# A change to a kernel

A Trainium2 kernel in raw Bass. Each change is traced through the code before it is run; then its result is given, and at the end why.

## The inputs

From the reference program:

~~~python
kernel_name = 'mk_adaln_ffn_d1_seqx_r8_30df48'
_drawn_inputs = setup_inputs
def setup_inputs(seed: int=0):
    np.random.seed(seed)
    _w = jnp.asarray
    def _rec_inputs():
        import jax
        import jax.numpy as jnp
        _rk = jax.random.key(seed)
        x = -7.109e-05 + 0.9999 * jax.random.normal(jax.random.fold_in(_rk, 1), (8, 128, 512), jnp.float32)
        _lenS = 128 - jax.random.randint(jax.random.fold_in(_rk, 7), (8,), 0, max(1, 128 // 4) + 1, jnp.int32)
        _lenS2 = 128 - jax.random.randint(jax.random.fold_in(_rk, 8), (8,), 0, max(1, 128 // 4) + 1, jnp.int32)
        itok_B_0_15 = jax.random.randint(jax.random.fold_in(_rk, 11), (8,), 0, 16, jnp.int32)
        return (x, itok_B_0_15)
    x, itok_B_0_15 = _rec_inputs()
    def _L0_cond_setup():
        import jax, jax.numpy as jnp
        import numpy as np
        SCALING = 16.0 / 16
        key = jax.random.key(seed)
        k1, k2, k3, k4, k5 = jax.random.split(key, 5)
        B, S, D_IN, D_OUT, R, N_ADPT = (8, 256, 512, 512, 16, 16)
        x = jax.random.normal(k1, (B, S, D_IN), dtype=jnp.float32)
        adapter_indices = jax.random.randint(k2, (B,), 0, N_ADPT, dtype=jnp.int32)
        W = jax.random.normal(k3, (D_IN, D_OUT), dtype=jnp.float32) * 0.02
        lora_A = jax.random.normal(k4, (N_ADPT, D_IN, R), dtype=jnp.float32) * 0.02
        lora_B = jax.random.normal(k5, (N_ADPT, R, D_OUT), dtype=jnp.float32) * 0.02
        return {'x': x, 'adapter_indices': adapter_indices, 'W': W, 'lora_A': lora_A, 'lora_B': lora_B}
    _L0_cond_all = _L0_cond_setup()
    _L0_cond_in = {k: v for k, v in _L0_cond_all.items() if k in ('W', 'lora_A', 'lora_B')}
    del _L0_cond_all
    def _L0_ffn_setup():
        import jax, jax.numpy as jnp
        import numpy as np
        BATCH, TOK, DIM, OUT = (4, 256, 512, 512)
        E, R, TOP_K = (8, 16, 2)
        SCALING = 16.0 / R
        key = jax.random.key(seed)
        ks = jax.random.split(key, 6)
        return {'x': jax.random.normal(ks[0], (BATCH, TOK, DIM), dtype=jnp.float32), 'W_base': jax.random.normal(ks[1], (OUT, DIM), dtype=jnp.float32) / np.sqrt(DIM), 'b_base': jax.random.normal(ks[2], (OUT,), dtype=jnp.float32) * 0.01, 'W_gate': jax.random.normal(ks[3], (E, DIM), dtype=jnp.float32) * 0.01, 'A': jax.random.normal(ks[4], (E, R, DIM), dtype=jnp.float32) / np.sqrt(DIM), 'B': jax.random.normal(ks[5], (OUT, OUT // OUT * R * 0 + R), dtype=jnp.float32)[None].repeat(E, 0) * 0.0 + jax.random.normal(ks[5], (E, OUT, R), dtype=jnp.float32) * 0.02}
    _L0_ffn_all = _L0_ffn_setup()
    _L0_ffn_in = {k: v for k, v in _L0_ffn_all.items() if k in ('W_base', 'b_base', 'W_gate', 'A', 'B')}
    del _L0_ffn_all
    return {'x': x, 'itok_B_0_15': itok_B_0_15, 'L0_cond_W': _L0_cond_in['W'], 'L0_cond_lora_A': _L0_cond_in['lora_A'], 'L0_cond_lora_B': _L0_cond_in['lora_B'], 'L0_ffn_W_base': _L0_ffn_in['W_base'], 'L0_ffn_b_base': _L0_ffn_in['b_base'], 'L0_ffn_W_gate': _L0_ffn_in['W_gate'], 'L0_ffn_A': _L0_ffn_in['A'], 'L0_ffn_B': _L0_ffn_in['B']}
def setup_inputs(seed=0):
    import zlib
    import numpy as np
    out = dict(_drawn_inputs(seed))
    spreads = {}
    factors = {'L0_ffn_b_base': 6.242, 'L0_ffn_W_gate': 7.537}
    for name, (base, spread) in spreads.items():
        noise = np.random.default_rng([zlib.crc32(name.encode()), seed]).standard_normal(out[name].shape)
        drawn = base * np.exp(spread * noise) if base else spread * noise
        out[name] = jnp.asarray(drawn.astype(out[name].dtype))
    for name, factor in factors.items():
        out[name] = (out[name] * factor).astype(out[name].dtype)
    return out
~~~

## The kernel

This version passes the check below. Parts that the changes do not touch are left out, as marked.

~~~python
from contextlib import ExitStack
import concourse.bass as bass
from concourse import mybir
F32 = mybir.dt.float32
F32R = mybir.dt.float32r
U32 = mybir.dt.uint32
ALU = mybir.AluOpType
ACT = mybir.ActivationFunctionType
P = 128
NT = 8
D = 512
KC = D // P
R = 16
NA = 16
E = 8
ER = E * R
GH = E + ER
WIDE = GH + D
HALF = D // 2
LEFT = GH + HALF
OWN = R + LEFT
TOP = 2
PAIRS = NT // 2
SEVEN = (2, 3)
X5, X3, C01, C23, X4 = range(5)
SUM1, SUM6, SUM7 = range(3)
Q = 64
ONES = 3 * R
ROWS = ONES + 2
COLS = Q + ROWS
FIRST = D - P
UNSPLIT = KC - 1
WARM_UPS = 24
X_EARLY = 4
DMA = 16
def adaln_ffn_kernel(nc, x_t, itok, fold_in, lora, ffn_b, bias, out):
    ctx = ExitStack()
    with ctx:
        def sb(name, shape, dt=F32):
            return ctx.enter_context(nc.sbuf_tensor(name, shape, dt))
        def sem(name):
            return ctx.enter_context(nc.semaphore(name))
        w_raw = sb("w_raw", [P, KC, D + WIDE])
        lora_raw = sb("lora_raw", [P, NT + 1, 2 * KC * R])
        x_raw = sb("x_raw", [P, NT, KC, P])
# ... lines 46 to 48 left out
        wt_lo = sb("wt_lo", [P, KC, D], F32R)
        wg_hi = sb("wg_hi", [P, KC, WIDE], F32R)
        wg_lo = sb("wg_lo", [P, KC, WIDE], F32R)
        lb_hi = sb("lb_hi", [P, KC, 2, PAIRS, R], F32R)
        lb_lo = sb("lb_lo", [P, KC, 2, PAIRS, R], F32R)
        x_hi = sb("x_hi", [P, NT, KC, P], F32R)
        x_lo = sb("x_lo", [P, NT, KC, P], F32R)
        ffn_b_hi = sb("ffn_b_hi", [P, D], F32R)
        ffn_b_lo = sb("ffn_b_lo", [P, D], F32R)
        bias_hi = sb("bias_hi", [1, D], F32R)
        bias_lo = sb("bias_lo", [1, D], F32R)
        c_hi = sb("c_hi", [P, 5, 2, OWN + R], F32R)
        c_lo = sb("c_lo", [P, 5, 2, OWN + R], F32R)
        cl_hi = c_hi[:, C01:C23 + 1].rearrange("p w c n -> p (w c) n")
        cl_lo = c_lo[:, C01:C23 + 1].rearrange("p w c n -> p (w c) n")
        cr_hi = sb("cr_hi", [P, 2, HALF], F32R)
        cr_lo = sb("cr_lo", [P, 2, HALF], F32R)
        cs_hi = sb("cs_hi", [P, 3, 2, HALF], F32R)
        cs_lo = sb("cs_lo", [P, 3, 2, HALF], F32R)
        bw_hi = sb("bw_hi", [P, WIDE], F32R)
        bw_lo = sb("bw_lo", [P, WIDE], F32R)
        bw_rows = sb("bw_rows", [P, 2, PAIRS, WIDE], F32R)
        xa_rows = sb("xa_rows", [P, 2, P])
        xa_t = sb("xa_t", [P, 2, P], F32R)
        top_val = sb("top_val", [P, 2, 8])
        top_idx = sb("top_idx", [P, 2, 8], U32)
        top_prob = sb("top_prob", [P, 2, TOP])
        onehot = sb("onehot", [P, 2, TOP, E])
        weighted = sb("weighted", [P, 2, TOP, E])
        route = sb("route", [P, 2, E])
        hw = sb("hw", [P, 2, ER])
        hw_hi = sb("hw_hi", [P, 2, P], F32R)
        hw_lo = sb("hw_lo", [P, 2, P], F32R)
        la_diff = sb("la_diff", [P, 2, 2, R])
        table_warm = sb("table_warm", [P, 1])
        ident = sb("ident", [P, P])
        expert_id = sb("expert_id", [P, E])
        def part(flat, at, *shape):
            size = 1
            for n in shape:
                size *= n
            letters = "abc"[:len(shape)]
            return flat[:, at:at + size].rearrange(f"p ({' '.join(letters)}) -> p {' '.join(letters)}",
                                                   **dict(zip(letters, shape)))
# ... lines 93 to 101 left out
        bank = [ctx.enter_context(nc.psum_tensor(f"bank{i}", [P, 512], F32)) for i in range(8)]
# ... lines 103 to 111 left out
        lora_loaded, ffn_b_loaded, bias_loaded = sem("lora_loaded"), sem("ffn_b_loaded"), sem("bias_loaded")
        ident_zero, ident_ready, const_ready = (
            sem("ident_zero"), sem("ident_ready"), sem("const_ready"))
        w_hi_done, w_lo_done = sem("w_hi_done"), sem("w_lo_done")
        gh0_hi_done, gh0_lo_done = sem("gh0_hi_done"), sem("gh0_lo_done")
        lb_hi_done, lb_lo_done = sem("lb_hi_done"), sem("lb_lo_done")
        x_hi_done, x_lo_done = sem("x_hi_done"), sem("x_lo_done")
        ffn_b_hi_done, ffn_b_lo_done = sem("ffn_b_hi_done"), sem("ffn_b_lo_done")
        bias_hi_done, bias_lo_done = sem("bias_hi_done"), sem("bias_lo_done")
        c01_raw_done, b22_raw_done = sem("c01_raw_done"), sem("b22_raw_done")
        x5_hi_gh_moved, x5_lo_gh_moved = sem("x5_hi_gh_moved"), sem("x5_lo_gh_moved")
        x4_summed, x4_hi_done, x4_lo_done = sem("x4_summed"), sem("x4_hi_done"), sem("x4_lo_done")
        x3_summed, x3_hi_done, x3_lo_done = sem("x3_summed"), sem("x3_hi_done"), sem("x3_lo_done")
        x3_gh_done = sem("x3_gh_done")
        cs_summed, cs_hi_done, cs_lo_done = sem("cs_summed"), sem("cs_hi_done"), sem("cs_lo_done")
        x_summed = [sem(f"x_summed{k}") for k in range(len(SEVEN))]
        x_mixed = [sem(f"x_mixed{k}") for k in range(len(SEVEN))]
        xd_hi_done, xd_lo_done = sem("xd_hi_done"), sem("xd_lo_done")
        la_diff_done = sem("la_diff_done")
        m5_done, m4_done, m1_done = sem("m5_done"), sem("m4_done"), sem("m1_done")
        m5_copied, m4_copied, right_a_copied = sem("m5_copied"), sem("m4_copied"), sem("right_a_copied")
        e_done, z_done, u1_done, u2_done = sem("e_done"), sem("z_done"), sem("u1_done"), sem("u2_done")
        last_right_done = sem("last_right_done")
        cl_summed, cl_plus_i, cl_hi_done, cl_lo_done = sem("cl_summed"), sem("cl_plus_i"), sem("cl_hi_done"), sem("cl_lo_done")
        cr_summed, cr_plus_i, cr_hi_done, cr_lo_done = sem("cr_summed"), sem("cr_plus_i"), sem("cr_hi_done"), sem("cr_lo_done")
        bw_summed, bw_hi_done, bw_lo_done = sem("bw_summed"), sem("bw_hi_done"), sem("bw_lo_done")
        even_zeros, odd_zeros = sem("even_zeros"), sem("odd_zeros")
        bw_loaded = [sem(f"bw_loaded{q}") for q in range(PAIRS)]
        bias_rows_loaded = sem("bias_rows_loaded")
        la_hi_done, la_lo_done = sem("la_hi_done"), sem("la_lo_done")
        left_done, xa_hi_done, xa_done, t1_done, xa_t_done = (
            sem("left_done"), sem("xa_hi_done"), sem("xa_done"), sem("t1_done"), sem("xa_t_done"))
        lg_done, lz_done, gate_step, top_done, prob_done, hw_done = (
            sem("lg_done"), sem("lz_done"), sem("gate_step"), sem("top_done"), sem("prob_done"), sem("hw_done"))
        t2_done, hw_hi_done, hw_lo_done = sem("t2_done"), sem("hw_hi_done"), sem("hw_lo_done")
        zl_done, zr_done, yl_done, yr_done, out_stored = (
            sem("zl_done"), sem("zr_done"), sem("yl_done"), sem("yr_done"), sem("out_stored"))
        def raw_wt(m):
            return w_raw[:, m, 0:D]
        def raw_gh(m):
            return w_raw[:, m, D:D + GH]
        def wg_cols(m):
            return slice(GH, WIDE) if m == 0 else slice(0, WIDE)
        def raw_wg(m):
            return w_raw[:, m, D:][:, wg_cols(m)]
        def lb(t, h):
            return t[:, :, h]
        def raw_lb(h):
            return lora_raw[:, 0:NT, KC * R:].rearrange("p (q h) (c r) -> p h c q r", h=2, c=KC)[:, h]
        def raw_la(t):
            return lora_raw[:, t, 0:KC * R].rearrange("p (c r) -> p c r", c=KC)
        def own_cols(t):
            return slice(0, OWN) if t % 2 == 0 else slice(R, R + OWN)
        def a_cols(t):
            return slice(0, R) if t % 2 == 0 else slice(OWN, OWN + R)
        def left(t):
            return left_bank[t % 4]
        def right(t):
            return right_bank[t % 2][:, 0:HALF]
        def quarters(x, q):
            return x[:, 2 * q:2 * q + 2].rearrange("p t (h c) n -> p (t h) (c n)", h=2)
        def xd(x, q):
            return quarters(x, SEVEN.index(q))[:, 0:3]
        def xd_chunk(x, q, which, c):
            return xd(x, q)[:, which, c * P:(c + 1) * P]
        def xd_free(q):
            return 2 * SEVEN.index(q) + 1
        def mix(q):
            return part(x_flat, 2 * q * D, 3, HALF)
        def la_slot(q):
            return slice(0, R) if q % 2 == 0 else slice(OWN, OWN + R)
        def la_own(q):
            return own_cols(q)
        def fold_right(i):
            return bank[4 + i // 2][:, i % 2 * HALF:(i % 2 + 1) * HALF]
        GATE = slice(R, R + E)
        H = slice(R + E, R + GH)
        OUT_LEFT = slice(R + GH, OWN)
        LORA_LEFT = slice(R, OWN)
        A_RIGHT = slice(R, R + HALF)
        A_GH = slice(R + HALF, OWN)
        A_GATE = slice(R + HALF, R + HALF + E)
        A_H = slice(R + HALF + E, OWN)
        GH_COLS = slice(R, R + GH)
        M1_COLS = slice(HALF, 2 * HALF)
        def seven_a(t):
            return t // 2 in SEVEN and t % 2 == 0
        def gate_cols(t):
            return A_GATE if seven_a(t) else GATE
        def h_cols(t):
            return A_H if seven_a(t) else H
        def in_left_bank(t):
            return A_RIGHT if seven_a(t) else OUT_LEFT
        def y_of_left_bank(t):
            return slice(HALF, D) if seven_a(t) else slice(0, HALF)
        def y_of_right_bank(t):
            return slice(0, HALF) if seven_a(t) else slice(HALF, D)
        def sync_program(sp):
            sp.dma_start(w_raw[:, 0, 0:FIRST], fold_in[0, :, 0:FIRST]).then_inc(wa_loaded[0], DMA)
            sp.dma_start(w_raw[:, 0, D + GH:], fold_in[0, :, D + GH:]).then_inc(wb_loaded[0], DMA)
            for m in range(1, KC):
                sp.dma_start(w_raw[:, m, 0:D + GH], fold_in[m, :, 0:D + GH]).then_inc(wa_loaded[m], DMA)
                sp.dma_start(w_raw[:, m, D + GH:], fold_in[m, :, D + GH:]).then_inc(wb_loaded[m], DMA)
            def load_x(t):
                sp.dma_start(x_raw[:, t], x_t[t]).then_inc(x_loaded[t], DMA)
            load_x(0)
            load_x(1)
            sp.dma_start(ffn_b_raw[:], ffn_b).then_inc(ffn_b_loaded, DMA)
            sp.dma_start(bias_raw[:], bias).then_inc(bias_loaded, DMA)
            sp.wait_ge(lora_loaded, NT * DMA)
            for t in range(2, NT):
                load_x(t)
            def spread(part, n, q, loaded):
                for h in range(2):
                    sp.dma_start(bw_rows[h * Q + n * R:h * Q + (n + 1) * R, h, q, :].bitcast(F32),
                                 part[h * Q + q * R:h * Q + (q + 1) * R, :].bitcast(F32)).then_inc(loaded, DMA)
            sp.wait_ge(even_zeros, 1)
            sp.wait_ge(odd_zeros, 1)
            sp.wait_ge(bias_lo_done, 1)
            for h in range(2):
                for n, part_of_bias in enumerate((bias_hi, bias_lo)):
                    row = h * Q + ONES + n
                    for cols, of in ((slice(0, HALF), slice(HALF, D)), (slice(HALF + GH, WIDE), slice(0, HALF))):
                        sp.dma_start(bw_rows[row:row + 1, h, :, cols].bitcast(F32),
                                     part_of_bias[:, of].bitcast(F32).unsqueeze(1).broadcast_to([1, PAIRS, HALF])
                                     ).then_inc(bias_rows_loaded, DMA)
            sp.wait_ge(cl_hi_done, KC)
            sp.dma_start(c_hi[:, X5, :, A_GH].bitcast(F32), c_hi[:, C23, :, GH_COLS].bitcast(F32)).then_inc(x5_hi_gh_moved, DMA)
            sp.wait_ge(cl_lo_done, KC)
            sp.dma_start(c_lo[:, X5, :, A_GH].bitcast(F32), c_lo[:, C23, :, GH_COLS].bitcast(F32)).then_inc(x5_lo_gh_moved, DMA)
            sp.wait_ge(bw_hi_done, 2)
            spread(bw_hi, 0, 0, bw_loaded[0])
            spread(bw_hi, 2, 0, bw_loaded[0])
            sp.wait_ge(bw_lo_done, 2)
            spread(bw_lo, 1, 0, bw_loaded[0])
            for q in range(1, PAIRS):
                spread(bw_hi, 0, q, bw_loaded[q])
                spread(bw_hi, 2, q, bw_loaded[q])
                spread(bw_lo, 1, q, bw_loaded[q])
            for t in range(NT - 1):
                sp.wait_ge(yl_done, t + 1)
                if t == NT - 2:
                    sp.wait_ge(last_right_done, 1)
                else:
                    sp.wait_ge(yr_done, t + 1)
                sp.dma_start(out[t], y_out[:, t]).then_inc(out_stored, DMA)
            sp.wait_ge(last_right_done, 2)
            sp.dma_start(out[NT - 1, :, HALF:], y_out[:, NT - 1, HALF:]).then_inc(out_stored, DMA)
            sp.wait_ge(out_stored, (NT + 1) * DMA)
        def gpsimd_program(pool):
            _, adapters = nc.values_load_multi_w_load_instructions(
                itok[0:1, :], engines=[mybir.EngineType.Pool], min_val=0, max_val=NA - 1)
            for b in range(NT):
                pool.dma_start(lora_raw[:, b, :], lora[bass.ds(adapters[b], 1), :, :].rearrange("a p c -> (a p) c")).then_inc(lora_loaded, DMA)
            nc.gpsimd.memset(ident[:], 0.0).then_inc(ident_zero, 1)
            pool.wait_ge(ident_zero, 1)
            nc.gpsimd.affine_select(out=ident[:], in_=ident[:], compare_op=ALU.not_equal, fill=1.0, base=0,
                                    pattern=[[-1, P]], channel_multiplier=1).then_inc(ident_ready, 1)
            nc.gpsimd.iota(expert_id[:], pattern=[[1, E]], base=0, channel_multiplier=0,
                           allow_small_or_imprecise_dtypes=True).then_inc(const_ready, 1)
            nc.gpsimd.memset(xa_rows[:], 0.0).then_inc(const_ready, 1)
            pool.wait_ge(const_ready, 2)
            for h in range(2):
                nc.gpsimd.memset(xa_rows[:, :, h * Q + ONES:h * Q + ROWS], 1.0).then_inc(const_ready, 1)
            pool.wait_ge(const_ready, 4)
            nc.gpsimd.memset(bw_rows[:, 1].bitcast(F32), 0.0).then_inc(odd_zeros, 1)
            pool.wait_ge(odd_zeros, 1)
            pool.wait_ge(even_zeros, 1)
            def split_la(t):
                if t >= 2:
                    pool.wait_ge(left_done, t - 1)
                nc.gpsimd.tensor_copy(cl_hi[:, :, a_cols(t)], raw_la(t)).then_inc(la_hi_done, 1)
                pool.wait_ge(la_hi_done, t + 1)
                nc.gpsimd.tensor_tensor(cl_lo[:, :, a_cols(t)], raw_la(t), cl_hi[:, :, a_cols(t)].bitcast(F32),
                                        ALU.subtract).then_inc(la_lo_done, 1)
                pool.wait_ge(la_lo_done, t + 1)
            def sum_x(q):
                x, k = quarters(x_raw, q), SEVEN.index(q)
                pool.wait_ge(x_loaded[2 * q], DMA)
                pool.wait_ge(x_loaded[2 * q + 1], DMA)
                pool.wait_ge(x_lo_done, 2 * k + 2)
                nc.gpsimd.tensor_tensor(x_mix[k][:, SUM1], x[:, 0], x[:, 3], ALU.add).then_inc(x_mixed[k], 1)
                nc.gpsimd.tensor_tensor(x_mix[k][:, SUM6], x[:, 2], x[:, 0], ALU.subtract).then_inc(x_mixed[k], 1)
                nc.gpsimd.tensor_tensor(x_mix[k][:, SUM7], x[:, 1], x[:, 3], ALU.subtract).then_inc(x_mixed[k], 1)
            def sum_x_inner(q):
                x, k = quarters(x_raw, q), SEVEN.index(q)
                pool.wait_ge(x_mixed[k], 3)
                nc.gpsimd.tensor_tensor(x[:, 1:3], x[:, 1:3], x[:, 0:4:3], ALU.add).then_inc(x_summed[k], 1)
            def split_la_pair(q):
                a, b, k, slot = 2 * q, 2 * q + 1, SEVEN.index(q), la_slot(q)
# ... lines 302 to 305 left out
                outer = flat[:, first:first + 2 * (whole + 2 * R)].rearrange(
                    "p (w s) -> p w s", w=2)[:, :, 0:2 * R].rearrange("p w (c r) -> p w c r", c=2)
                pool.wait_ge(left_done, 2 * SEVEN[0] - 1 + q % 2)
                nc.gpsimd.tensor_tensor(la_diff[:], outer, inner, ALU.subtract).then_inc(la_diff_done, 1)
                nc.gpsimd.tensor_copy(c_hi[:, X5:C01 + 1:2, :, slot], inner).then_inc(la_hi_done, 1)
                pool.wait_ge(la_diff_done, k + 1)
                nc.gpsimd.tensor_copy(c_hi[:, X3:X4 + 1:3, :, slot], la_diff[:]).then_inc(la_hi_done, 1)
                pool.wait_ge(la_hi_done, a + 1)
                nc.gpsimd.tensor_tensor(c_lo[:, X5:C01 + 1:2, :, slot], inner, c_hi[:, X5:C01 + 1:2, :, slot].bitcast(F32),
                                        ALU.subtract).then_inc(la_lo_done, 1)
                pool.wait_ge(la_hi_done, b + 1)
                nc.gpsimd.tensor_tensor(c_lo[:, X3:X4 + 1:3, :, slot], la_diff[:], c_hi[:, X3:X4 + 1:3, :, slot].bitcast(F32),
                                        ALU.subtract).then_inc(la_lo_done, 1)
                pool.wait_ge(la_lo_done, b + 1)
            def sum_u2(q):
                k = SEVEN.index(q)
                pool.wait_ge(z_done, k + 1)
                pool.wait_ge(hw_done, 2 * q + 2)
                pool.wait_ge(u1_done, k + 1)
                nc.gpsimd.tensor_tensor(mix(q)[:, 2], mix(q)[:, 2], mix(q)[:, 0], ALU.add).then_inc(u2_done, 1)
            pool.wait_ge(lora_loaded, NT * DMA)
            split_la(0)
            split_la(1)
# ... lines 329 to 337 left out
        def scalar_program(act):
            act.dma_start(w_raw[:, 0, FIRST:D + GH], fold_in[0, :, FIRST:D + GH]).then_inc(w_first_loaded, DMA)
            nc.scalar.activation(table_warm[:], nc.const_aps.tensor(0.0, [P, 1], F32), ACT.Sigmoid)
            act.wait_ge(w_first_loaded, DMA)
            for m in range(KC):
# ... lines 343 to 347 left out
                else:
                    nc.scalar.copy(wg_hi[:, m, :], raw_wg(m)).then_inc(w_hi_done, 1)
            nc.scalar.copy(wg_hi[:, 0, 0:GH], raw_gh(0)).then_inc(gh0_hi_done, 1)
            def split_x(t):
                act.wait_ge(x_loaded[t], DMA)
                nc.scalar.copy(x_hi[:, t], x_raw[:, t]).then_inc(x_hi_done, 1)
# ... lines 354 to 362 left out
            def copy_c01_raw(i):
                act.wait_ge(cl_lo_done, i + 1)
                nc.scalar.copy(raw_c01[:, i], bank[i][:, 0:LEFT]).then_inc(c01_raw_done, 1)
            def copy_b22_raw():
                act.wait_ge(cr_lo_done, 2)
                nc.scalar.copy(raw_b22[:], bank[5][:].rearrange("p (c n) -> p c n", c=2)).then_inc(b22_raw_done, 1)
            for i in range(KC):
                act.wait_ge(cl_summed, i + 1)
                if i < 2:
                    act.wait_ge(cl_plus_i, i + 1)
                nc.scalar.copy(cl_hi[:, i, LORA_LEFT], bank[i][:, 0:LEFT]).then_inc(cl_hi_done, 1)
            act.wait_ge(cr_summed, 1)
            nc.scalar.copy(cr_hi[:].rearrange("p c n -> p (c n)"), bank[4][:]).then_inc(cr_hi_done, 1)
# ... lines 376 to 387 left out
            def split_x_outer(q):
                nc.scalar.copy(quarters(x_hi, q)[:, 0:4:3], quarters(x_raw, q)[:, 0:4:3]).then_inc(x_hi_done, 1)
            def split_x_inner(q):
                act.wait_ge(x_summed[SEVEN.index(q)], 1)
                nc.scalar.copy(quarters(x_hi, q)[:, 1:3], quarters(x_raw, q)[:, 1:3]).then_inc(x_hi_done, 1)
            def split_xd(q):
                act.wait_ge(x_mixed[SEVEN.index(q)], 3)
                act.wait_ge(lg_done, xd_free(q))
                nc.scalar.copy(xd(x_hi, q), x_mix[SEVEN.index(q)]).then_inc(xd_hi_done, 1)
            def split_cs(which, n):
                act.wait_ge(cs_summed, n)
                nc.scalar.copy(cs_hi[:, which], cs_raw[which]).then_inc(cs_hi_done, 1)
# ... lines 400 to 404 left out
            act.wait_ge(x4_summed, 2)
            nc.scalar.copy(c_hi[:, X4, :, LORA_LEFT], x4_raw).then_inc(x4_hi_done, 1)
            act.wait_ge(x4_hi_done, 1)
            nc.scalar.mul(c_hi[:, X3, :, A_GH], c_hi[:, X4, :, GH_COLS].bitcast(F32), -1.0).then_inc(x3_gh_done, 1)
            def copy_xa_t(q):
                act.wait_ge(t1_done, q + 1)
                if q >= 2:
                    act.wait_ge(lz_done, q - 1)
                nc.scalar.copy(xa_t[0:COLS, q % 2, :], t1_bank[0:COLS, 0:P]).then_inc(xa_t_done, 1)
            def prob_top(t):
                act.wait_ge(top_done, t + 1)
                for n in range(TOP):
                    nc.scalar.activation(top_prob[:, t % 2, n:n + 1], top_val[:, t % 2, 1 - n:2 - n], ACT.Sigmoid,
                                         bias=top_val[:, t % 2, n:n + 1], scale=-1.0).then_inc(prob_done, 1)
            def split_hw(t):
                act.wait_ge(t2_done, t + 1)
                if t >= 2:
                    act.wait_ge(zr_done, t - 1)
                nc.scalar.copy(hw_hi[:, t % 2, :], t2_bank[:, 0:P]).then_inc(hw_hi_done, 1)
            def copy_left(t):
                act.wait_ge(zl_done, t + 1)
                nc.scalar.copy(y_out[:, t, y_of_left_bank(t)], left(t)[:, in_left_bank(t)]).then_inc(yl_done, 1)
            def copy_right(t):
                act.wait_ge(zr_done, t + 1)
                nc.scalar.copy(y_out[:, t, y_of_right_bank(t)], right(t)).then_inc(yr_done, 1)
            def copy_m5(q):
                act.wait_ge(m5_done, SEVEN.index(q) + 1)
                act.wait_ge(x_lo_done, 2 * q + 2)
                nc.scalar.copy(mix(q)[:, 1], left(2 * q)[:, A_RIGHT]).then_inc(m5_copied, 1)
            def copy_m4(q):
                act.wait_ge(m4_done, SEVEN.index(q) + 1)
                nc.scalar.copy(mix(q)[:, 0], left(2 * q + 1)[:, OUT_LEFT]).then_inc(m4_copied, 1)
            def copy_right_a(q):
                act.wait_ge(xa_done, 2 * q + 1)
                nc.scalar.copy(mix(q)[:, 2], left(2 * q)[:, A_RIGHT]).then_inc(right_a_copied, 1)
            copy_xa_t(0)
            split_x_inner(2)
# ... lines 442 to 474 left out
            prob_top(5)
            copy_m5(3)
            copy_m4(3)
            split_hw(4)
            split_xd(3)
            copy_right_a(3)
            split_hw(5)
            copy_xa_t(3)
            prob_top(6)
            copy_left(4)
            copy_right(4)
            prob_top(7)
            copy_right(5)
            split_hw(6)
            copy_left(5)
            split_hw(7)
            copy_left(6)
            copy_left(7)
            act.wait_ge(yl_done, NT)
            act.dma_start(out[NT - 1, :, 0:HALF], y_out[:, NT - 1, 0:HALF]).then_inc(out_stored, DMA)
        def vector_program(dve):
            nc.vector.memset(bw_rows[:, 0].bitcast(F32), 0.0).then_inc(even_zeros, 1)
            def lo(out, raw, hi, done):
                nc.vector.tensor_tensor(out, raw, hi.bitcast(F32), ALU.subtract).then_inc(done, 1)
            dve.wait_ge(wb_loaded[0], DMA)
            nc.vector.tensor_copy(wg_hi[:, 0, GH:LEFT], w_raw[:, 0, D + GH:D + LEFT]).then_inc(wb_left_hi_done, 1)
            dve.wait_ge(wb_left_hi_done, 1)
            for m in range(KC):
                dve.wait_ge(w_hi_done, 2 * m + 1)
                lo(wt_lo[:, m, :], raw_wt(m), wt_hi[:, m, :], w_lo_done)
                dve.wait_ge(w_hi_done, 2 * m + 2)
                lo(wg_lo[:, m, wg_cols(m)], raw_wg(m), wg_hi[:, m, wg_cols(m)], w_lo_done)
            dve.wait_ge(gh0_hi_done, 1)
            lo(wg_lo[:, 0, 0:GH], raw_gh(0), wg_hi[:, 0, 0:GH], gh0_lo_done)
            def split_x(t):
                dve.wait_ge(x_hi_done, t + 1)
                lo(x_lo[:, t], x_raw[:, t], x_hi[:, t], x_lo_done)
            split_x(0)
            split_x(1)
            dve.wait_ge(bias_hi_done, 1)
            lo(bias_lo[:], bias_raw[:], bias_hi[:], bias_lo_done)
            for h in range(2):
                dve.wait_ge(lb_hi_done, h + 1)
# ... lines 518 to 520 left out
            def split_left(i):
                dve.wait_ge(cl_hi_done, i + 1)
                lo(cl_lo[:, i, LORA_LEFT], bank[i][:, 0:LEFT], cl_hi[:, i, LORA_LEFT], cl_lo_done)
            dve.wait_ge(ident_ready, 1)
            for i in range(2):
                dve.wait_ge(cl_summed, i + 1)
                diag = bank[i][:, GH + i * P:GH + (i + 1) * P]
                nc.vector.tensor_tensor(diag, diag, ident[:], ALU.add).then_inc(cl_plus_i, 1)
            for i in range(KC):
                split_left(i)
            dve.wait_ge(cr_summed, 2)
            for n in range(2):
                diag = bank[5][:, n * (HALF + P):n * (HALF + P) + P]
                add = nc.vector.tensor_tensor(diag, diag, ident[:], ALU.add)
            add.then_inc(cr_plus_i, 1)
            dve.wait_ge(cr_hi_done, 1)
# ... lines 537 to 540 left out
            b12, b22 = (bank[4 + n][:].rearrange("p (c n) -> p c n", c=2) for n in range(2))
            b11 = raw_c01[:, :, GH:]
            dve.wait_ge(b22_raw_done, 1)
            nc.vector.tensor_tensor(x3_raw, b12, raw_b22, ALU.subtract).then_inc(x3_summed, 1)
            dve.wait_ge(c01_raw_done, 2)
            nc.vector.tensor_tensor(cs_raw[SUM6], b12, b11, ALU.add).then_inc(cs_summed, 1)
            dve.wait_ge(bw_hi_done, 1)
            lo(bw_lo[:, HALF:], bwl_bank[:, 0:LEFT], bw_hi[:, HALF:], bw_lo_done)
            dve.wait_ge(bw_hi_done, 2)
            lo(bw_lo[:, 0:HALF], bwr_bank[:, 0:HALF], bw_hi[:, 0:HALF], bw_lo_done)
            nc.vector.tensor_tensor(cs_raw[SUM1], b22, b11, ALU.add).then_inc(cs_summed, 1)
            split_x(3)
            for n in (1, 0):
                nc.vector.tensor_tensor(x4_raw[:, n], bank[2 + n][:, 0:LEFT], raw_c01[:, n], ALU.subtract).then_inc(x4_summed, 1)
                nc.vector.tensor_tensor(cs_raw[SUM7][:, n], bank[2 + n][:, GH:LEFT], raw_b22[:, n], ALU.add).then_inc(cs_summed, 1)
            def split_x_outer(q):
                dve.wait_ge(x_hi_done, 2 * q + 1)
                lo(quarters(x_lo, q)[:, 0:4:3], quarters(x_raw, q)[:, 0:4:3], quarters(x_hi, q)[:, 0:4:3], x_lo_done)
            def split_x_inner(q):
                dve.wait_ge(x_hi_done, 2 * q + 2)
                lo(quarters(x_lo, q)[:, 1:3], quarters(x_raw, q)[:, 1:3], quarters(x_hi, q)[:, 1:3], x_lo_done)
            def split_xd(q):
                dve.wait_ge(xd_hi_done, SEVEN.index(q) + 1)
                lo(xd(x_lo, q), x_mix[SEVEN.index(q)], xd(x_hi, q), xd_lo_done)
            def split_cs(which, n):
                dve.wait_ge(cs_hi_done, n)
                lo(cs_lo[:, which], cs_raw[which], cs_hi[:, which], cs_lo_done)
            def sum_z(q):
                k = SEVEN.index(q)
                dve.wait_ge(right_a_copied, k + 1)
                nc.vector.tensor_tensor(mix(q)[:, 2], mix(q)[:, 2], left(2 * q + 1)[:, OUT_LEFT], ALU.subtract).then_inc(z_done, 1)
            def sum_e(q):
                k = SEVEN.index(q)
                dve.wait_ge(m5_copied, k + 1)
                dve.wait_ge(m4_copied, k + 1)
                nc.vector.tensor_tensor(mix(q)[:, 0], mix(q)[:, 0], mix(q)[:, 1], ALU.subtract).then_inc(e_done, 1)
            def seed_u(q):
                k = SEVEN.index(q)
                dve.wait_ge(e_done, k + 1)
                dve.wait_ge(m1_done, k + 1)
                dve.wait_ge(yr_done, 2 * q - 1)
                nc.vector.tensor_tensor(right(2 * q), first_bank[:, M1_COLS], mix(q)[:, 0], ALU.add).then_inc(u1_done, 1)
                dve.wait_ge(u1_done, k + 1)
                dve.wait_ge(z_done, k + 1)
                dve.wait_ge(yr_done, 2 * q)
                nc.vector.tensor_tensor(right(2 * q + 1), right(2 * q), mix(q)[:, 2], ALU.add).then_inc(u2_done, 1)
            def sum_u1(q):
                k = SEVEN.index(q)
                dve.wait_ge(e_done, k + 1)
                dve.wait_ge(m1_done, k + 1)
                nc.vector.tensor_tensor(mix(q)[:, 0], first_bank[:, M1_COLS], mix(q)[:, 0], ALU.add).then_inc(u1_done, 1)
            steps = [0]
            def step(instruction):
                instruction.then_inc(gate_step, 1)
                steps[0] += 1
                dve.wait_ge(gate_step, steps[0])
            def split_xa(t):
                q = t // 2
                dve.wait_ge(left_done, t + 1)
                if q >= 2:
                    dve.wait_ge(t1_done, q - 1)
                cols = la_slot(q) if q in SEVEN else a_cols(t)
                xa = left(t)[:, cols].unsqueeze(1).broadcast_to([P, 2, R])
                at = t % 2 * Q
                rows = xa_rows[:, q % 2, at:at + ONES].rearrange("p (n r) -> p n r", n=3)
                nc.vector.tensor_copy(rows[:, 0:2, :].bitcast(F32R), xa).then_inc(xa_hi_done, 1)
                dve.wait_ge(xa_hi_done, t + 1)
                nc.vector.tensor_tensor(rows[:, 2, :].bitcast(F32R), xa[:, 0, :], rows[:, 0, :], ALU.subtract).then_inc(xa_done, 1)
            def split_hw(t):
                dve.wait_ge(hw_hi_done, t + 1)
                if t >= 2:
                    dve.wait_ge(zr_done, t - 1)
                lo(hw_lo[:, t % 2, :], t2_bank[:, 0:P], hw_hi[:, t % 2, :], hw_lo_done)
            def gate(t):
# ... lines 615 to 617 left out
                dve.wait_ge(lg_done, t // 2 + 1)
                nc.vector.max(top_val[:, n], logits).then_inc(top_done, 1)
                dve.wait_ge(top_done, t + 1)
                step(nc.vector.max_index(top_idx[:, n], top_val[:, n], logits))
# ... lines 622 to 629 left out
                nc.vector.tensor_tensor(hw[:, n].rearrange("p (e r) -> p e r", e=E), h,
                                        route[:, n].unsqueeze(2).broadcast_to([P, E, R]), ALU.mult).then_inc(hw_done, 1)
            dve.wait_ge(const_ready, 4)
            split_xa(0)
            split_xa(1)
# ... lines 635 to 676 left out
            dve.wait_ge(zr_done, NT - 1)
            nc.vector.tensor_tensor(y_out[:, NT - 2, 0:HALF], right(NT - 2), mix(3)[:, 0], ALU.add).then_inc(last_right_done, 1)
            dve.wait_ge(u2_done, len(SEVEN))
            dve.wait_ge(zr_done, NT)
            nc.vector.tensor_tensor(y_out[:, NT - 1, HALF:], right(NT - 1), mix(3)[:, 2], ALU.add).then_inc(last_right_done, 1)
        def tensor_program(pe):
            def product(out, a_hi, a_lo, b_hi, b_lo, first, last):
                nc.tensor.matmul(out, a_hi, b_hi, start=first, stop=False, skip_group_check=True)
                nc.tensor.matmul(out, a_hi, b_lo, start=False, stop=False, skip_group_check=True)
                return nc.tensor.matmul(out, a_lo, b_hi, start=False, stop=last, skip_group_check=True)
            def fold_pass(m, w, wg):
                cols = slice(GH, LEFT) if m == 0 else slice(0, LEFT)
                for i in range(UNSPLIT if m == 0 else KC):
                    rows = slice(i * P, (i + 1) * P)
                    nc.tensor.matmul(bank[i][:, cols], w[:, m, rows], wg[:, m, cols],
                                     start=False, stop=False, skip_group_check=True)
                    nc.tensor.matmul(fold_right(i), w[:, m, rows], wg[:, m, LEFT:],
                                     start=False, stop=False, skip_group_check=True)
            def Left(t, chunks):
# ... lines 696 to 708 left out
                if chunks[-1] == KC - 1:
                    mm.then_inc(left_done, 1)
            def Right(t, chunks):
                if t >= 2 and chunks[0] == 0:
# ... lines 713 to 723 left out
            def seven_left(t, c0, which, q, first):
                own = la_own(q)
                for c in range(2):
                    mm = product(left(t)[:, own], x_hi[:, t if which in (X5, X3) else 2 * q + 1, c0 + c, :],
                                 x_lo[:, t if which in (X5, X3) else 2 * q + 1, c0 + c, :],
                                 c_hi[:, which, c, own], c_lo[:, which, c, own], first and c == 0, False)
                return mm
            def M5(q):
                pe.wait_ge(x_lo_done, 2 * q + 2)
                pe.wait_ge(la_lo_done, 2 * q + 2)
                pe.wait_ge(yl_done, 2 * q - 3)
                if q == SEVEN[0]:
                    pe.wait_ge(cr_lo_done, 2)
                    pe.wait_ge(x5_hi_gh_moved, DMA)
                    pe.wait_ge(x5_lo_gh_moved, DMA)
                seven_left(2 * q, 2, X5, q, True).then_inc(m5_done, 1)
            def M4(q):
                pe.wait_ge(yl_done, 2 * q - 2)
                if q == SEVEN[0]:
                    pe.wait_ge(x4_lo_done, 1)
                seven_left(2 * q + 1, 2, X4, q, True).then_inc(m4_done, 1)
            def M3(q):
                if q == SEVEN[0]:
                    pe.wait_ge(x3_lo_done, 1)
                    pe.wait_ge(x3_gh_done, 2)
                pe.wait_ge(m5_copied, SEVEN.index(q) + 1)
                seven_left(2 * q, 0, X3, q, False).then_inc(left_done, 1)
            def M2(q):
                pe.wait_ge(m4_copied, SEVEN.index(q) + 1)
                seven_left(2 * q + 1, 0, C01, q, False).then_inc(left_done, 1)
            def seven_right(out, q, which, done, seeded, chunks=(0, 1)):
                pe.wait_ge(xd_lo_done, SEVEN.index(q) + 1)
                if q == SEVEN[0]:
                    pe.wait_ge(cs_lo_done, done)
                for c in chunks:
                    mm = product(out, xd_chunk(x_hi, q, which, c), xd_chunk(x_lo, q, which, c),
                                 cs_hi[:, which, c, :], cs_lo[:, which, c, :], c == 0 and not seeded, False)
                return mm
            def M1(q):
                seven_right(first_bank[:, M1_COLS], q, SUM1, 1, False).then_inc(m1_done, 1)
            def M7(q):
                if q == SEVEN[0]:
                    pe.wait_ge(u2_done, 1)
                pe.wait_ge(yr_done, 2 * q - 1)
                seven_right(right(2 * q), q, SUM7, 2, q == SEVEN[0])
            def M6(q, chunks):
                pe.wait_ge(yr_done, 2 * q)
                seven_right(right(2 * q + 1), q, SUM6, 3, q == SEVEN[0], chunks)
            def T1(q):
                pe.wait_ge(xa_done, 2 * q + 2)
                if q == 0:
                    pe.wait_ge(ident_ready, 1)
                    pe.wait_ge(const_ready, 4)
                    pe.wait_ge(cs_summed, 3)
                if q - 1 in SEVEN:
                    pe.wait_ge(u1_done, SEVEN.index(q - 1) + 1)
                if q >= 1:
                    pe.wait_ge(xa_t_done, q)
                nc.tensor.transpose(t1_bank[0:COLS, 0:P], xa_rows[:, q % 2, 0:COLS], ident[:]).then_inc(t1_done, 1)
            def Lora_left(q):
                pe.wait_ge(xa_t_done, q + 1)
                if q == 0:
                    pe.wait_ge(even_zeros, 1)
                    pe.wait_ge(odd_zeros, 1)
                    pe.wait_ge(bias_rows_loaded, 8 * DMA)
                pe.wait_ge(bw_loaded[q], 6 * DMA)
                if q in SEVEN:
                    pe.wait_ge(right_a_copied, SEVEN.index(q) + 1)
                    pe.wait_ge(z_done, SEVEN.index(q) + 1)
                for t in (2 * q, 2 * q + 1):
                    cols = slice(0, LEFT) if seven_a(t) else slice(HALF, WIDE)
                    mm = nc.tensor.matmul(left(t)[:, LORA_LEFT], xa_t[0:COLS, q % 2, :], bw_rows[0:COLS, t % 2, q, cols],
                                          start=False, stop=False, skip_group_check=True)
                mm.then_inc(lg_done, 1)
            def Lora_right(q, tiles):
                for t in tiles:
                    cols = slice(HALF + GH, WIDE) if seven_a(t) else slice(0, HALF)
                    mm = nc.tensor.matmul(right(t), xa_t[0:COLS, q % 2, :], bw_rows[0:COLS, t % 2, q, cols],
                                          start=False, stop=False, skip_group_check=True)
                mm.then_inc(lz_done, 1)
            def T2(t):
                pe.wait_ge(hw_done, t + 1)
                if t == 0:
                    pe.wait_ge(bw_lo_done, 2)
                if t >= 1:
                    pe.wait_ge(hw_lo_done, t)
                nc.tensor.transpose(t2_bank[:, 0:P], hw[:, t % 2, :], ident[:]).then_inc(t2_done, 1)
            def Delta(t):
                if t == 0:
                    pe.wait_ge(ffn_b_lo_done, 1)
                pe.wait_ge(hw_lo_done, t + 1)
                def in_left():
                    cols = y_of_left_bank(t)
                    product(left(t)[:, in_left_bank(t)], hw_hi[:, t % 2, :], hw_lo[:, t % 2, :],
                            ffn_b_hi[:, cols], ffn_b_lo[:, cols], False, True).then_inc(zl_done, 1)
                def in_right():
                    cols = y_of_right_bank(t)
                    product(right(t), hw_hi[:, t % 2, :], hw_lo[:, t % 2, :],
                            ffn_b_hi[:, cols], ffn_b_lo[:, cols], False, True).then_inc(zr_done, 1)
                if t == NT - 1:
                    in_right()
                    in_left()
                else:
                    in_left()
                    in_right()
            ones = nc.const_aps.tensor(1.0, [P, P], mybir.dt.bfloat16)
            for _ in range(WARM_UPS):
                nc.tensor.matmul(bwr_bank[:, 0:P], ones, ones, start=True, stop=True)
            pe.wait_ge(w_first_loaded, DMA)
            for i in (3, 0, 1, 2):
                if i == 0:
                    pe.wait_ge(wa_loaded[0], DMA)
                nc.tensor.matmul(bank[i][:, 0:GH], w_raw[:, 0, i * P:(i + 1) * P], raw_gh(0),
                                 start=True, stop=False, skip_group_check=True)
            pe.wait_ge(wb_loaded[0], DMA)
            for out, cols in ((bank[UNSPLIT][:, GH:LEFT], slice(D + GH, D + LEFT)), (fold_right(UNSPLIT), slice(D + LEFT, D + WIDE))):
                nc.tensor.matmul(out, w_raw[:, 0, UNSPLIT * P:(UNSPLIT + 1) * P], w_raw[:, 0, cols],
                                 start=(cols.stop == D + WIDE), stop=False, skip_group_check=True)
            for m in range(KC - 1):
                if m == 0:
                    pe.wait_ge(w_hi_done, 1)
                    pe.wait_ge(wb_left_hi_done, 1)
                    for i in range(UNSPLIT):
                        nc.tensor.matmul(bank[i][:, GH:LEFT], wt_hi[:, 0, i * P:(i + 1) * P], wg_hi[:, 0, GH:LEFT],
                                         start=False, stop=False, skip_group_check=True)
                    pe.wait_ge(w_hi_done, 2)
                    for i in range(UNSPLIT):
                        nc.tensor.matmul(fold_right(i), wt_hi[:, 0, i * P:(i + 1) * P], wg_hi[:, 0, LEFT:],
                                         start=(i == 0), stop=False, skip_group_check=True)
                else:
# ... lines 854 to 865 left out
            for i in range(KC):
# ... lines 867 to 869 left out
                if i % 2 == 1:
                    mm.then_inc(cr_summed, 1)
            pe.wait_ge(lb_lo_done, 2)
            pe.wait_ge(gh0_lo_done, 1)
            for m in range(KC):
                b_hi, b_lo = lb_hi[:, m].rearrange("p h q r -> p (h q r)"), lb_lo[:, m].rearrange("p h q r -> p (h q r)")
                product(bwl_bank[:, 0:LEFT], b_hi, b_lo, wg_hi[:, m, 0:LEFT], wg_lo[:, m, 0:LEFT], m == 0, m == KC - 1)
                mm = product(bwr_bank[:, 0:HALF], b_hi, b_lo, wg_hi[:, m, LEFT:], wg_lo[:, m, LEFT:], m == 0, m == KC - 1)
            mm.then_inc(bw_summed, 1)
            ALL = (0, 1, 2, 3)
            Left(0, ALL)
# ... lines 881 to 936 left out
def kernel(x, itok_B_0_15, L0_cond_W, L0_cond_lora_A, L0_cond_lora_B, L0_ffn_W_base, L0_ffn_b_base,
# ... lines 938 to 942 left out
    def chunked(w):
        return a(w).reshape(KC, P, -1)
# ... lines 945 to 958 left out
    args = [nc.dram_tensor(name, v.shape, mybir.dt.from_np(v.dtype), kind="ExternalInput").ap()
            for name, v in arrays.items()]
    out = nc.dram_tensor("out", (NT, P, D), F32, kind="ExternalOutput").ap()
# ... lines 962 to 965 left out
~~~

## The check

Each version is built for the chip and then run in the instruction-level simulator with its race detector on. The run must end, and the outputs must be finite and agree with the reference within bounds. A version can fail by a data race, a semaphore race, a deadlock, NaN or inf, wrong values, a read of memory that it has not written, or a refusal by the build. The simulator fills memory that was never written with NaN and refuses most reads of bytes that still belong to an earlier tile.

## Change 1, to the kernel above

~~~diff
--- before.py
+++ after.py
@@ -67,7 +67,7 @@
         cs_lo = sb("cs_lo", [P, 3, 2, HALF], F32R)
         bw_hi = sb("bw_hi", [P, WIDE], F32R)
         bw_lo = sb("bw_lo", [P, WIDE], F32R)
-        bw_rows = sb("bw_rows", [P, 2, PAIRS, WIDE], F32R)
+        bw_rows = sb("bw_rows", [P, PAIRS, WIDE], F32R)
         xa_rows = sb("xa_rows", [P, 2, P])
         xa_t = sb("xa_t", [P, 2, P], F32R)
         top_val = sb("top_val", [P, 2, 8])
@@ -135,7 +135,7 @@
         cl_summed, cl_plus_i, cl_hi_done, cl_lo_done = sem("cl_summed"), sem("cl_plus_i"), sem("cl_hi_done"), sem("cl_lo_done")
         cr_summed, cr_plus_i, cr_hi_done, cr_lo_done = sem("cr_summed"), sem("cr_plus_i"), sem("cr_hi_done"), sem("cr_lo_done")
         bw_summed, bw_hi_done, bw_lo_done = sem("bw_summed"), sem("bw_hi_done"), sem("bw_lo_done")
-        even_zeros, odd_zeros = sem("even_zeros"), sem("odd_zeros")
+        bias_rows_zeroed = sem("bias_rows_zeroed")
         bw_loaded = [sem(f"bw_loaded{q}") for q in range(PAIRS)]
         bias_rows_loaded = sem("bias_rows_loaded")
         la_hi_done, la_lo_done = sem("la_hi_done"), sem("la_lo_done")
@@ -160,6 +160,8 @@
             return lora_raw[:, 0:NT, KC * R:].rearrange("p (q h) (c r) -> p h c q r", h=2, c=KC)[:, h]
         def raw_la(t):
             return lora_raw[:, t, 0:KC * R].rearrange("p (c r) -> p c r", c=KC)
+        def lora_rows(t):
+            return slice(t % 2 * Q, t % 2 * Q + ROWS)
         def own_cols(t):
             return slice(0, OWN) if t % 2 == 0 else slice(R, R + OWN)
         def a_cols(t):
@@ -223,16 +225,15 @@
                 load_x(t)
             def spread(part, n, q, loaded):
                 for h in range(2):
-                    sp.dma_start(bw_rows[h * Q + n * R:h * Q + (n + 1) * R, h, q, :].bitcast(F32),
+                    sp.dma_start(bw_rows[h * Q + n * R:h * Q + (n + 1) * R, q, :].bitcast(F32),
                                  part[h * Q + q * R:h * Q + (q + 1) * R, :].bitcast(F32)).then_inc(loaded, DMA)
-            sp.wait_ge(even_zeros, 1)
-            sp.wait_ge(odd_zeros, 1)
+            sp.wait_ge(bias_rows_zeroed, 1)
             sp.wait_ge(bias_lo_done, 1)
             for h in range(2):
                 for n, part_of_bias in enumerate((bias_hi, bias_lo)):
                     row = h * Q + ONES + n
                     for cols, of in ((slice(0, HALF), slice(HALF, D)), (slice(HALF + GH, WIDE), slice(0, HALF))):
-                        sp.dma_start(bw_rows[row:row + 1, h, :, cols].bitcast(F32),
+                        sp.dma_start(bw_rows[row:row + 1, :, cols].bitcast(F32),
                                      part_of_bias[:, of].bitcast(F32).unsqueeze(1).broadcast_to([1, PAIRS, HALF])
                                      ).then_inc(bias_rows_loaded, DMA)
             sp.wait_ge(cl_hi_done, KC)
@@ -273,10 +274,6 @@
             pool.wait_ge(const_ready, 2)
             for h in range(2):
                 nc.gpsimd.memset(xa_rows[:, :, h * Q + ONES:h * Q + ROWS], 1.0).then_inc(const_ready, 1)
-            pool.wait_ge(const_ready, 4)
-            nc.gpsimd.memset(bw_rows[:, 1].bitcast(F32), 0.0).then_inc(odd_zeros, 1)
-            pool.wait_ge(odd_zeros, 1)
-            pool.wait_ge(even_zeros, 1)
             def split_la(t):
                 if t >= 2:
                     pool.wait_ge(left_done, t - 1)
@@ -493,7 +490,7 @@
             act.wait_ge(yl_done, NT)
             act.dma_start(out[NT - 1, :, 0:HALF], y_out[:, NT - 1, 0:HALF]).then_inc(out_stored, DMA)
         def vector_program(dve):
-            nc.vector.memset(bw_rows[:, 0].bitcast(F32), 0.0).then_inc(even_zeros, 1)
+            nc.vector.memset(bw_rows[:, :, HALF:HALF + GH].bitcast(F32), 0.0).then_inc(bias_rows_zeroed, 1)
             def lo(out, raw, hi, done):
                 nc.vector.tensor_tensor(out, raw, hi.bitcast(F32), ALU.subtract).then_inc(done, 1)
             dve.wait_ge(wb_loaded[0], DMA)
@@ -783,8 +780,6 @@
             def Lora_left(q):
                 pe.wait_ge(xa_t_done, q + 1)
                 if q == 0:
-                    pe.wait_ge(even_zeros, 1)
-                    pe.wait_ge(odd_zeros, 1)
                     pe.wait_ge(bias_rows_loaded, 8 * DMA)
                 pe.wait_ge(bw_loaded[q], 6 * DMA)
                 if q in SEVEN:
@@ -792,13 +787,13 @@
                     pe.wait_ge(z_done, SEVEN.index(q) + 1)
                 for t in (2 * q, 2 * q + 1):
                     cols = slice(0, LEFT) if seven_a(t) else slice(HALF, WIDE)
-                    mm = nc.tensor.matmul(left(t)[:, LORA_LEFT], xa_t[0:COLS, q % 2, :], bw_rows[0:COLS, t % 2, q, cols],
+                    mm = nc.tensor.matmul(left(t)[:, LORA_LEFT], xa_t[lora_rows(t), q % 2, :], bw_rows[lora_rows(t), q, cols],
                                           start=False, stop=False, skip_group_check=True)
                 mm.then_inc(lg_done, 1)
             def Lora_right(q, tiles):
                 for t in tiles:
                     cols = slice(HALF + GH, WIDE) if seven_a(t) else slice(0, HALF)
-                    mm = nc.tensor.matmul(right(t), xa_t[0:COLS, q % 2, :], bw_rows[0:COLS, t % 2, q, cols],
+                    mm = nc.tensor.matmul(right(t), xa_t[lora_rows(t), q % 2, :], bw_rows[lora_rows(t), q, cols],
                                           start=False, stop=False, skip_group_check=True)
                 mm.then_inc(lz_done, 1)
             def T2(t):
~~~

### Trace

1. The diff, in order.
 - `bw_rows` goes from `[P, 2, PAIRS, WIDE]` to `[P, PAIRS, WIDE]`.
 - Semaphores `even_zeros` and `odd_zeros` go; `bias_rows_zeroed` comes.
 - `lora_rows(t)` is new: a slice of ROWS partitions from 0 or 64.
 - `spread` and the bias-row DMAs lose the `h` index; sync waits on `bias_rows_zeroed`.
 - Pool loses its wait for `const_ready` 4, the memset of `bw_rows[:, 1]`, and two waits.
 - Vector's memset now covers `bw_rows[:, :, HALF:HALF + GH]`.
 - `Lora_left` loses two waits; both Lora functions contract over `lora_rows(t)` instead of `0:COLS`.

2. Numbers. Q=64, R=16, ONES=48, ROWS=50, COLS=114. HALF=256, GH=8+128=136, LEFT=392, WIDE=648. So `lora_rows` is 0:50 for even t and 64:114 for odd t. `bw_rows` shrinks from 2·4·648·4=20736 bytes per partition to 10368, so space only falls.

3. Do even and odd tiles now overwrite each other in the single copy? In `spread`, h=0 writes partitions 0:16 (n=0), 16:32 (n=1), 32:48 (n=2); h=1 writes 64:80, 80:96, 96:112. Bias rows are 48, 49 and 112, 113. All are disjoint, so one copy holds both tiles of each pair.

4. Is every byte the matmuls read written? For q=0 and even t the rows are 0:50. Rows 0:48 get full WIDE from three `spread` calls, since neither side slices the columns. Rows 48 and 49 get columns 0:256 and 392:648 from the bias DMAs, for all PAIRS. Columns 256:392 of those rows come only from the memset, whose range `HALF:HALF + GH` is exactly 256:392, on all partitions and all four q. For odd t the rows 64:114 are covered likewise. The same holds at q=2 and q=3, because `spread` runs for every q. Partitions 50:64 keep unwritten columns, but `lora_rows` never reaches them. The NaN suspicion ends there.

5. Do the column choices still fit? `Lora_left` uses 0:392 or 256:648, both 392 wide, into `LORA_LEFT`, 16:408, also 392. `Lora_right` uses 392:648 or 0:256, both 256 wide. For a seven_a tile (t=4 or 6), left takes bias columns 0:256 plus the zero columns 256:392. For the others, left takes zeros and then 392:648. The gate and H columns receive no bias in either case.

6. Memset against DMA writes. The memset touches partitions 0:48 in columns that `spread` later writes. Sync executes `sp.wait_ge(bias_rows_zeroed, 1)` before the bias DMAs, and all `spread` calls come later in sync's program. The memset increments that semaphore once, and its only waiter asks for 1, so the count is unambiguous.

7. The tensor engine no longer waits for zeros directly. Is its read of columns 256:392 in row 48 ordered after the memset? At q=0 it does `pe.wait_ge(bias_rows_loaded, 8 * DMA)`. The loops issue 2·2·2=8 DMAs, each giving 16, so 128 needs all of them, and all were issued after sync had waited for the memset. The chain is memset, sync, DMA, tensor. For `bw_loaded[q]`, three `spread` calls of two DMAs give 6·16=96, unchanged and equal to the wait. Later q run on the same tensor queue after q=0.

8. What else did Pool's removed waits protect? The `const_ready` 4 wait stood before the removed memset. `xa_rows` gets zeros, then `pool.wait_ge(const_ready, 2)`, then ones on partition-spanning column ranges 48:50 and 112:114, which are disjoint. Vector waits for `const_ready` 4 before `split_xa(0)`, and `T1(0)` waits for 4 too. Pool's next visible work, `split_la`, writes `cl_hi[:, :, a_cols(t)]` after the `lora_loaded` wait and touches neither `xa_rows` nor `bw_rows`. `sum_x` has its own waits on `x_loaded` and `x_lo_done`. Part of the Pool program is left out, but no remaining name there can use the deleted semaphores unless the diff missed it, and the printed waits cover the printed accesses.

9. Is the new operand legal? Both operands of each matmul start at the same partition, 0 or 64, with 50 partitions: 0:50 and 64:114. The Trainium skill's TensorE page has the row position follow the start partitions of the two operands, at 0/32/64/96. 50 rows from 64 stay inside the upper 64. The stationary operand is `[50, 128]`, the moving one `[50, 392]` or `[50, 256]`; the output is 128 partitions and under 512 fp32. Both operands remain F32R, as declared. The skill does not say that this dtype is barred from a row tile.

10. Row tiles bring a new hazard: the PSUM page says matmuls of different row tiles must not access one bank at the same time. `Lora_left` writes `left(2q)` from rows 0 and `left(2q+1)` from rows 64; `left_bank[t % 4]` gives indices 0,1, then 2,3, then 0,1, then 2,3. `Lora_right` uses `right_bank[t % 2]`. Parity of t fixes both the row tile and the bank index, so a Lora write into a given bank always uses the same row tile. `left` and `right` also carry 128-row products, which occupy all row groups. The bank assignment itself is left out, but in the printed code the two left entries of a pair do not share an index, nor do its two right entries.

11. Does `lg_done` on the odd matmul alone still cover the even one? Vector reads both left banks after it. The TensorE page states that matmuls start and complete in program order, and that one increment on the last tile's matmul is sound across packed tiles. The same covers `lz_done`, which guards `copy_xa_t` overwriting `xa_t[0:COLS, q % 2]`.

12. Do the values survive? Each tile formerly contracted 114 rows, with the other tile's rows and 50:64 multiplied by zeros. Now only its own 50 remain: `split_xa` puts hi, hi, residue at offsets 0, 16, 32 from `t % 2 * Q`, matching bw_hi, bw_lo, bw_hi, then two ones rows against bias hi and lo. The transpose puts these columns on partitions `lora_rows(t)`, and `copy_xa_t` copies 0:114 including both ranges. Only zero products were dropped.

13. Weighing. No fault survived. The riskiest new access is the read of `bw_rows` row 48 or 112 in columns 256:392, closed by the memset range and by sync's wait on `bias_rows_zeroed` ahead of the DMAs counted in `bias_rows_loaded`. What remains is the 64-row tile placement, which the parity of t keeps to separate banks. The forecast is a pass.

Verdict before the run: it passes the check (chance of passing: 88 in 100).

### Result

The version passed the check. It also gave the right result on a Trainium2 chip.

## Why change 1 passed

A near version read memory that it had not written, or went out of bounds:

~~~text
RuntimeError: Attempt to read data for sbuf tensor bw_rows (id: 31) accessed memory that's partially uninitialized
~~~

From that version to this one:

~~~diff
--- before.py
+++ after.py
@@ -136,4 +136,5 @@
         cr_summed, cr_plus_i, cr_hi_done, cr_lo_done = sem("cr_summed"), sem("cr_plus_i"), sem("cr_hi_done"), sem("cr_lo_done")
         bw_summed, bw_hi_done, bw_lo_done = sem("bw_summed"), sem("bw_hi_done"), sem("bw_lo_done")
+        bias_rows_zeroed = sem("bias_rows_zeroed")
         bw_loaded = [sem(f"bw_loaded{q}") for q in range(PAIRS)]
         bias_rows_loaded = sem("bias_rows_loaded")
@@ -227,4 +228,5 @@
                     sp.dma_start(bw_rows[h * Q + n * R:h * Q + (n + 1) * R, q, :].bitcast(F32),
                                  part[h * Q + q * R:h * Q + (q + 1) * R, :].bitcast(F32)).then_inc(loaded, DMA)
+            sp.wait_ge(bias_rows_zeroed, 1)
             sp.wait_ge(bias_lo_done, 1)
             for h in range(2):
@@ -489,4 +491,5 @@
             act.dma_start(out[NT - 1, :, 0:HALF], y_out[:, NT - 1, 0:HALF]).then_inc(out_stored, DMA)
         def vector_program(dve):
+            nc.vector.memset(bw_rows[:, :, HALF:HALF + GH].bitcast(F32), 0.0).then_inc(bias_rows_zeroed, 1)
             def lo(out, raw, hi, done):
                 nc.vector.tensor_tensor(out, raw, hi.bitcast(F32), ALU.subtract).then_inc(done, 1)
~~~

The place most easily broken is columns 256:392 of the four bias rows of `bw_rows`: partitions 48, 49, 112 and 113. The bias DMAs write only `slice(0, HALF)` and `slice(HALF + GH, WIDE)`, that is 0:256 and 392:648. `spread` fills only partitions 0:48 and 64:112. Yet `Lora_left` reads `bw_rows[lora_rows(t), q, cols]` with columns 0:392 or 256:648, and `lora_rows` is 0:50 or 64:114, so every left matmul reads the gap.

The single writer of those bytes is `nc.vector.memset(bw_rows[:, :, HALF:HALF + GH].bitcast(F32), 0.0)`. Sync passes `sp.wait_ge(bias_rows_zeroed, 1)` before it issues the eight bias DMAs, and the tensor engine waits for `bias_rows_loaded` at 8·16 = 128, so the zeros are ordered before the read.

The near version lacks exactly the semaphore, the wait and the memset. Its message names `bw_rows` as "partially uninitialized", which fits rows written at both ends and not in the middle; the message does not name the reading instruction, likely the first `Lora_left` matmul. The rule on unwritten reads is the check's own.

The new contraction over 50 rows drops only products that the old full memsets made zero.

The trace in hindsight. Step 4 decided it: it matched the read range with the three writers and found that the memset alone covers 256:392; steps 6 and 7 closed the order. Recounted: 8 bias DMAs, 6·16 = 96 for `bw_loaded[q]`, 114 = 64 + 50. One step is false in part. Step 10 says "Parity of t fixes both the row tile and the bank index", but the left index is `t % 4`, so tiles 0 and 2 share a parity and not an index; its conclusion that a bank always gets the same row tile still holds, because the index fixes the parity. Step 10 also rested partly on left-out lines, since the definitions of `left_bank` and `right_bank` are not printed. The simulator and chip runs gave right results, which settles the doubt about 50-row operands in F32R for these shapes.

To carry over. When full-buffer zeroing is narrowed or a matmul's contraction rows are cut, list for each remaining operand row which columns each writer fills, and check that the last gap has a writer ordered before the read.
